# A change to a kernel

A Trainium2 kernel in raw Bass. Each change is traced through the code before it is run; then its result is given, and at the end why.

## The inputs

The reference program's inputs, by name, type and shape:

~~~text
L0_attn_hidden_states: float32 [8, 512, 128]
L0_attn_Wq: float32 [128, 256]
L0_attn_Wk: float32 [128, 256]
L0_attn_Wv: float32 [128, 128]
L0_attn_Wo: float32 [128, 128]
L0_ffn_Wg: float32 [128, 512]
L0_ffn_bg: float32 [512]
L0_ffn_Wu: float32 [128, 512]
L0_ffn_bu: float32 [512]
L0_ffn_Wd: float32 [512, 128]
L0_ffn_bd: float32 [128]
L0_ffn_Wq: float32 [128, 512]
L0_ffn_keys: float32 [4, 64, 2, 64]
L0_ffn_down_embed: float32 [512, 128]
L0_ffn_up_embed: float32 [512, 128]
L1_attn_norm1_w: float32 [128]
L1_attn_norm2_w: float32 [128]
L1_attn_in_proj_w: float32 [128, 512]
L1_attn_in_proj_b: float32 [512]
L1_attn_conv_w: float32 [256, 1, 3]
L1_attn_conv_b: float32 [256]
L1_attn_dt_w: float32 [256, 64]
L1_attn_dt_b: float32 [64]
L1_attn_bp_w: float32 [256, 64]
L1_attn_bp_b: float32 [64]
L1_attn_cp_w: float32 [256, 64]
L1_attn_cp_b: float32 [64]
L1_attn_s2i_w: float32 [64, 256]
L1_attn_s2i_b: float32 [256]
L1_attn_D_param: float32 [256]
L1_attn_out_w: float32 [256, 128]
L1_attn_out_b: float32 [128]
L1_attn_gate_w: float32 [128, 4]
L1_attn_gate_b: float32 [4]
L1_attn_e_w1: float32 [4, 128, 512]
L1_attn_e_b1: float32 [4, 512]
L1_attn_e_w2: float32 [4, 512, 128]
L1_attn_e_b2: float32 [4, 128]
L1_ffn_Wqkv: float32 [6, 128, 3072]
L1_ffn_q_scale: float32 [6, 64]
L1_ffn_k_scale: float32 [6, 64]
L1_ffn_Wo: float32 [6, 1024, 128]
L1_ffn_ln_g: float32 [6, 128]
L1_ffn_ln_b: float32 [6, 128]
L1_ffn_W1: float32 [6, 128, 682]
L1_ffn_b1: float32 [6, 682]
L1_ffn_W2: float32 [6, 341, 128]
L1_ffn_b2: float32 [6, 128]
~~~

## The kernel

This version passes the check below. Parts that the changes do not touch are left out, as marked.

~~~python
from contextlib import ExitStack
import numpy as np
import concourse.bass as bass
from concourse import mybir
from concourse.alu_op_type import AluOpType as ALU
ACT = mybir.ActivationFunctionType
F32 = mybir.dt.float32
F32R = mybir.dt.float32r
BF16 = mybir.dt.bfloat16
AX = mybir.AxisListType
P = 128
SEQS, SEQ = 8, 512
TILE = 128
TILES = SEQ // TILE
DEPTH = 6
HEADS, DH = 16, 64
HALF = DH // 2
WIN = 32
KEYS = 2 * WIN
WINDOWS = SEQ // WIN
# ... lines 21 to 25 left out
PAIRS = HEADS // 2
SIDES = 2
HS = HEADS // SIDES
PS = HS // 2
NS = SIDES * TILES
JOBS = 8
H_QK = 0
H_V = H_QK + JOBS * 2 * P
H_P = H_V + HEADS * DH
# ... lines 35 to 45 left out
class Turn:
    def __init__(self, layer, seq, per_layer):
        self.layer, self.seq, self.per_layer = layer, seq, per_layer
        self.first = isinstance(layer, int) and layer == 0 and seq == 0
    def value(self, per, n):
        return self.layer * (self.per_layer * per) + (self.seq * per + n)
class Signal:
# ... lines 53 to 57 left out
    def up(self):
        self.n += 1
        return self.sem, 1
    def nth(self, n, turn=0):
        if isinstance(turn, Turn):
            value = turn.value(self.per, n + self.primed)
        else:
            value = turn * self.per + (n + self.primed) if self.per else n
        assert not isinstance(value, int) or value > 0
        return self.sem, value
    def last(self, turn=0):
# ... lines 69 to 71 left out
def network(nc, xf, wh_dram, wt_dram, tab_dram, const, depth, seqs):
    with ExitStack() as ctx:
        def sb(name, shape, dt=F32):
            return ctx.enter_context(nc.sbuf_tensor("c_" + name, shape, dt))
        def sig(name, per=0, primed=0):
            return Signal(ctx.enter_context(nc.semaphore("c_" + name)), per, primed)
        ident, ones_mean, ones_head, col = const.ident, const.mean, const.head, const.col
# ... lines 79 to 91 left out
        QK = sb("QK", [P, SIDES, 2, PS, SEQ])
        VO = sb("VO", [P, SIDES, WINDOWS // 2, VR])
        VE = sb("VE", [P, SIDES, WINDOWS // 2 - 1, VR])
        OT = sb("OT", [P, PAIRS, 2, WINDOWS // 2, WIN])
# ... lines 96 to 98 left out
        Pb = sb("Pb", [P, 2, HS, KEYS])
        PTs = sb("PTs", [P, PS, TILE])
        x1s = sb("x1s", [P, 1 + SEQ])
        csq = sb("csq", [P, SEQ])
# ... lines 103 to 106 left out
        S = ctx.enter_context(nc.psum_tensor("c_S", [P, 2, 2, 512], F32))
        PA = ctx.enter_context(nc.psum_tensor("c_PA", [P, 512], F32))
        PB = ctx.enter_context(nc.psum_tensor("c_PB", [P, 512], F32))
# ... lines 110 to 124 left out
        projected = sig("projected", 2 * JOBS)
        squared = sig("squared", 2 * JOBS)
        prods = sig("prods", 2 * JOBS)
        added = sig("added", JOBS)
        summed = sig("summed", JOBS)
        logs = sig("logs", JOBS)
        rinvs = sig("rinvs", JOBS)
        rotated = sig("rotated", JOBS)
        finished = sig("finished", JOBS)
        perm = [sig(f"perm{j}", 128) for j in range(JOBS)]
        v_done = sig("v_done", NS)
        v_put = sig("v_put", NS)
        ve_in = [sig(f"ve_in{i}", 64) for i in range(4)]
        s_done = sig("s_done", NS)
        maxed = sig("maxed", NS)
        exps = sig("exps", NS)
        rs_ready = sig("rs_ready", NS)
        p_ready = sig("p_ready", NS)
        pt_done = sig("pt_done", NS)
        pt_copied = sig("pt_copied", NS)
        pv_done = sig("pv_done", NS)
        po_copied = sig("po_copied", NS)
# ... lines 147 to 150 left out
        var_done = sig("var_done", 1)
        lnv = sig("lnv", 1)
# ... lines 153 to 161 left out
        def back(n, d, now, prev):
            return (n - d, now) if n >= d else (n - d + NS, prev)
        def job(n, now, nxt):
            return (n - 2) % NS, nxt if n >= 2 else now
        def job_before(n, now, nxt):
            return (n - 3) % NS, nxt if n >= 3 else now
        def v_unit(n, now, nxt):
            return (n + 3) % NS, nxt if n >= 5 else now
# ... lines 170 to 173 left out
        def keys(w):
            return WIN * max(w - 1, 0)
        def turns(eng, step):
            def one(now, nxt, prev, new=None, fresh=False):
                for n in range(NS):
                    step(n, now, nxt, prev, new, fresh)
            def at(l, s):
                return Turn(l, s, seqs)
            for n in range(2, NS):
# ... lines 183 to 192 left out
            for n in range(NS):
                step(n, None, None, at(l, seqs - 1), None, False)
        with nc.Block() as block:
            @block.sync
            def _(sp):
                def heads_of(layer):
                    return wh_dram[bass.ds(layer, 1)].rearrange("a p c -> (a p) c") if not isinstance(layer, int) else wh_dram[layer]
                def permute(j, turn):
                    side, sub, kind = j // 4, j % 4 // 2, j % 2
                    sp.wait_ge(*finished.nth(j + 1, turn))
                    for c in range(2):
                        for r in range(2):
                            for half in range(2):
                                i, to = HALF * (2 * c + r), 64 * r + HALF * half
                                sp.dma_start(QK[to:to + HALF, side, kind, 2 * sub + c, :], F[i:i + HALF, kind, half, :]).then_inc(perm[j].sem, 16)
                def shift_values(side, part, turn):
                    v = 4 * side + 2 * part
                    sp.wait_ge(*v_put.nth(v + 2, turn))
                    lo, hi = (0, 3) if part == 0 else (3, 7)
                    for r in range(2):
                        a, b = slice(64 * r, 64 * r + WIN), slice(64 * r + WIN, 64 * r + KEYS)
                        sp.dma_start(VE[a, side, lo:hi, :], VO[b, side, lo:hi, :]).then_inc(ve_in[2 * side + part].sem, 16)
                        sp.dma_start(VE[b, side, lo:hi, :], VO[a, side, lo + 1:hi + 1, :]).then_inc(ve_in[2 * side + part].sem, 16)
# ... lines 216 to 219 left out
                def load_values(side, layer):
                    sp.dma_start(WV[:, side, :], heads_of(layer)[:, H_V + VS * side:H_V + VS * side + VS]).then_inc(wv_in[side].sem, 16)
                def load_scales(layer):
                    sp.dma_start(WN[:, :], heads_of(layer)[:, H_P:]).then_inc(wp_in.sem, 16)
                def load_tail(layer, lo, hi, done, *free):
                    w = wt_dram[bass.ds(layer, 1)].rearrange("a p c -> (a p) c") if not isinstance(layer, int) else wt_dram[layer]
                    for f in free:
                        sp.wait_ge(*f)
# ... lines 228 to 235 stand in the diff
                    if new is not None:
                        if n == 0:
                            load_scales(new)
                            load_piece(0, new)
# ... lines 240 to 258 left out
                for side in range(SIDES):
                    load_values(side, 0)
# ... lines 261 to 266 left out
            def _(pool):
                nc.gpsimd.memset(x1s[:, 0:1], 0.0).then_inc(*zeroed.up())
                def normalise(n, turn):
                    pool.wait_ge(*rs_ready.nth(n + 1, turn))
                    p = Pb[:, n % 2]
                    nc.gpsimd.tensor_tensor(p, p, rs[:, n % 2, :].unsqueeze(2).broadcast_to([P, HS, KEYS]), ALU.mult).then_inc(*p_ready.up())
                def add_squares(j, turn):
                    pool.wait_ge(*squared.nth(2 * j + 2, turn))
                    nc.gpsimd.tensor_tensor(sq[:, 0], sq[:, 0], sq[:, 1], ALU.add).then_inc(*added.up())
                def rotate(j, turn):
                    pool.wait_ge(*prods.nth(2 * j + 2, turn))
                    if j >= 2:
                        pool.wait_ge(*perm[j - 2].nth(128, turn))
                    elif not turn.first:
                        pool.wait_ge(*perm[j - 2 + JOBS].nth(0, turn))
# ... lines 282 to 289 stand in the diff
                        rotate(j, tj)
                turns(pool, step)
# ... lines 292 to 298 stand in the diff
                def inverse_norm(j, turn):
                    act.wait_ge(*summed.nth(j + 1, turn))
                    nc.scalar.activation(lnr[:, :], PD[:, :], ACT.Ln, bias=col["tiny"], scale=float(2 ** LN_SHIFT)).then_inc(*logs.up())
                    act.wait_ge(*logs.nth(j + 1, turn))
                    nc.scalar.activation(PD[:, :], lnr[:, :], ACT.Exp, bias=col["shift"], scale=-0.5).then_inc(*rinvs.up())
                def exp(n, turn):
                    act.wait_ge(*maxed.nth(n + 1, turn))
                    if n >= 2 or not turn.first:
                        act.wait_ge(*pt_done.nth(n - 1, turn))
                        act.wait_ge(*rs_ready.nth(n - 1, turn))
                    for i in range(HS):
                        c, r = i // 2, i % 2
                        e = nc.scalar.activation(Pb[:, n % 2, i, :], S[:, n % 2, r, c * KEYS:(c + 1) * KEYS], ACT.Exp,
                                                 bias=nb[:, n % 2, r * PS + c:r * PS + c + 1], scale=1.0, accum_out=sums[:, n % 2, i:i + 1])
                    e.then_inc(*exps.up())
                def out_copy(n, turn):
                    side, i = divmod(n, TILES)
# ... lines 316 to 333 stand in the diff
                    m = FCH[c][1]
                    act.wait_ge(*g_done.nth(c + 1, turn))
                    nc.scalar.activation(hh[0:m, c], PC[0:m, :], ACT.Copy).then_inc(*g_copied.up())
                def gates(turn):
                    act.wait_ge(*g_copied.nth(3, turn))
                    for c, (_, m) in enumerate(FCH):
# ... lines 340 to 366 stand in the diff
                turns(act, step)
            @block.tensor
            def _(pe):
                def proj(j, half, turn, bank):
                    c = H_QK + j * 2 * P + half * P
                    w, x = slice(c, c + P), turn.seq % 2
# ... lines 373 to 398 stand in the diff
                    for a in range(2):
                        for r in range(2):
                            mm = nc.tensor.matmul(PB[64 * r:64 * r + 64, a * VR:(a + 1) * VR], xf[:, at + KEYS * a:at + KEYS * a + KEYS],
                                                  WV[:, side, r * VR:(r + 1) * VR], start=True, stop=True)
                    mm.then_inc(*v_done.up())
                def scores(n, turn):
                    side, i = divmod(n, TILES)
                    if n >= 2 or not turn.first:
                        pe.wait_ge(*po_copied.nth(n - 1, turn))
                    if i == 0:
                        for j in range(4 * side, 4 * side + 4):
                            pe.wait_ge(*perm[j].nth(128, turn))
                    for r in range(2):
                        nc.tensor.matmul(S[:, n % 2, r, 0:PS * KEYS], const.identb, const.mask[i > 0], start=True, stop=False, skip_group_check=True)
                    for c in range(PS):
                        for b in range(4):
                            q0, k0 = i * TILE + WIN * b, keys(4 * i + b)
                            for r in range(2):
                                rows = slice(64 * r, 64 * r + 64)
                                mm = nc.tensor.matmul(S[WIN * b:WIN * b + WIN, n % 2, r, c * KEYS:(c + 1) * KEYS], QK[rows, side, 0, c, q0:q0 + WIN],
                                                      QK[rows, side, 1, c, k0:k0 + KEYS], start=False, stop=c == PS - 1, skip_group_check=True)
                    mm.then_inc(*s_done.up())
                def turn_probs(n, turn):
                    pe.wait_ge(*p_ready.nth(n + 1, turn))
                    for c in range(PS):
                        mm = nc.tensor.transpose(S[:, n % 2, 0, c * TILE:(c + 1) * TILE],
                                                 Pb[:, n % 2, 2 * c:2 * c + 2, :].rearrange("p r k -> p (r k)"), ident)
                    mm.then_inc(*pt_done.up())
                def values(n, turn):
                    side, i = divmod(n, TILES)
                    if i % 2 == 0:
                        pe.wait_ge(*ve_in[2 * side + i // 2].nth(64, turn))
                    pe.wait_ge(*pt_copied.nth(n + 1, turn))
                    pe.nop(nofuse=True)
                    for c in range(PS):
                        for b in range(4):
# ... lines 435 to 441 stand in the diff
                    if p == 0:
                        pe.wait_ge(wo_in.sem, turn.layer * 16 + 16)
                        pe.wait_ge(*layer_done.nth(0, turn))
                    pe.wait_ge(*po_copied.nth(TILES * (p // PS + 1), turn))
                    for e in range(2):
                        w = (T_X if e else T_O) + p * P
                        mm = nc.tensor.matmul(PC[:, 256 * e:256 * e + 256], WT[:, w:w + P], OT[:, p, e].rearrange("p j q -> p (j q)"),
                                              start=p == 0 and e == 0, stop=p == PAIRS - 1, skip_group_check=True)
                    mm.then_inc(*wo_done.up())
# ... lines 451 to 459 stand in the diff
                        pe.wait_ge(wf_in.sem, turn.layer * 16 + 16)
                        pe.wait_ge(*xn_ready.nth(1, turn))
                    else:
                        pe.wait_ge(*g_copied.nth(c, turn))
                    nc.tensor.matmul(PC[0:m, :], WT[:, T_1 + FF + f:T_1 + FF + f + m], xn[:, :], start=True, stop=True).then_inc(*g_done.up())
                def value(c, turn):
                    f, m = FCH[c]
                    if c == 0:
                        pe.wait_ge(*g_copied.nth(3, turn))
                    else:
                        pe.wait_ge(*h_ready.nth(c, turn))
                    nc.tensor.matmul(PC[0:m, :], WT[:, T_1 + f:T_1 + f + m], xn[:, :], start=True, stop=True).then_inc(*u_done.up())
                def outer(turn):
                    pe.wait_ge(*h_ready.nth(3, turn))
                    for c, (_, m) in enumerate(FCH):
                        mm = nc.tensor.matmul(PC[:, :], WT[0:m, T_2 + c * P:T_2 + (c + 1) * P], hh[0:m, c], start=c == 0, stop=c == 2,
                                              skip_group_check=True)
# ... lines 477 to 537 stand in the diff
                def shift(turn, now):
                    if now and not now.first:
                        dve.wait_ge(*layer_done.nth(-2, now))
                    src, x = xf[:, turn.seq * (SEQ + 1):turn.seq * (SEQ + 1) + SEQ], turn.seq % 2
                    nc.vector.tensor_copy(xh[:, x], src).then_inc(*shifted.up())
                    dve.wait_ge(*shifted.nth(1, turn))
                    nc.vector.tensor_tensor(xl[:, x], src, xh[:, x].bitcast(F32), ALU.subtract).then_inc(*shifted.up())
                def products(j, half, turn):
                    kind = j % 2
# ... lines 547 to 553 stand in the diff
                        dve.wait_ge(*rotated.nth(j - 1, turn))
                    nc.vector.scalar_tensor_tensor(out=tAB[:, kind, half], in0=bank[:, :].unsqueeze(1).broadcast_to([P, 2, SEQ]),
                                                   scalar=WP[:, 2 * kind + half:2 * kind + half + 1], in1=table, op0=ALU.mult, op1=ALU.mult)\
                        .then_inc(*prods.up())
# ... lines 558 to 562 left out
                def v_copy(v, turn):
                    side, i = divmod(v, TILES)
                    dve.wait_ge(*v_done.nth(v + 1, turn))
                    if i == 0 and not turn.first:
                        dve.wait_ge(*pv_done.nth(TILES * side + TILES - NS, turn))
                    nc.vector.tensor_copy(VO[:, side, 2 * i:2 * i + 2, :].rearrange("p j c -> p (j c)"), PB[:, :]).then_inc(*v_put.up())
                def row_max(n, turn):
                    dve.wait_ge(*s_done.nth(n + 1, turn))
                    nc.vector.tensor_reduce(nb[:, n % 2].rearrange("p (r c) -> p r c", r=2),
                                            S[:, n % 2, :, 0:PS * KEYS].rearrange("p r (c k) -> p r c k", c=PS),
                                            AX.X, ALU.max, negate=True).then_inc(*maxed.up())
                def inv_sum(n, turn):
                    dve.wait_ge(*exps.nth(n + 1, turn))
                    if n >= 2 or not turn.first:
                        dve.wait_ge(*p_ready.nth(n - 1, turn))
                    nc.vector.reciprocal(rs[:, n % 2], sums[:, n % 2]).then_inc(*rs_ready.up())
                def pt_copy(n, turn):
                    dve.wait_ge(*pt_done.nth(n + 1, turn))
                    if n or not turn.first:
                        dve.wait_ge(*pv_done.nth(n, turn))
                    nc.vector.tensor_copy(PTs[:, :, :].rearrange("p c q -> p (c q)"), S[:, n % 2, 0, :]).then_inc(*pt_copied.up())
                HALVES = ((slice(0, 64), 0), (slice(64, P), 1))
                def in_order(a):
                    return a.rearrange("p (e j q) -> p j e q", e=2, q=WIN)
                def residual(turn):
                    dve.wait_ge(*wo_done.nth(PAIRS, turn))
                    at = turn.seq * (SEQ + 1)
                    for rows, skew in HALVES:
                        nc.vector.tensor_tensor(x1s[rows, skew:skew + SEQ].rearrange("p (j e q) -> p j e q", e=2, q=WIN), in_order(PC[rows, :]),
                                                xf[rows, at + skew:at + skew + SEQ].rearrange("p (j e q) -> p j e q", e=2, q=WIN), ALU.add)\
                            .then_inc(*x1_ready.up())
                def scale(turn):
                    dve.wait_ge(*rstd_ready.nth(1, turn))
                    nc.vector.scalar_tensor_tensor(out=xn[:, :], in0=PC[:, :], scalar=par("g"), in1=rstd[:, :],
                                                   op0=ALU.mult, op1=ALU.mult).then_inc(*xnorm.up())
                    dve.wait_ge(*xnorm.nth(1, turn))
                    nc.vector.tensor_scalar(xn[:, :], xn[:, :], par("b"), None, ALU.add).then_inc(*xn_ready.up())
                def hidden(c, turn):
                    m = FCH[c][1]
                    dve.wait_ge(*u_done.nth(c + 1, turn))
                    dve.wait_ge(*gelus.nth(c + 1, turn))
                    nc.vector.scalar_tensor_tensor(out=hh[0:m, c], in0=PC[0:m, :], scalar=par("b1", c)[0:m, :],
                                                   in1=hh[0:m, c], op0=ALU.add, op1=ALU.mult).then_inc(*h_ready.up())
                def finish_turn(turn):
                    dve.wait_ge(*w2_done.nth(1, turn))
                    at = turn.seq * (SEQ + 1)
                    for rows, skew in HALVES:
                        nc.vector.scalar_tensor_tensor(out=xf[rows, at + skew:at + skew + SEQ], in0=PC[rows, :], scalar=par("b2")[rows, :],
                                                       in1=x1s[rows, skew:skew + SEQ], op0=ALU.add, op1=ALU.add).then_inc(*layer_done.up())
# ... lines 612 to 618 left out
                    nc.vector.tensor_copy(hi, w).then_inc(*split.up())
                    dve.wait_ge(*split.nth(2 * k + 1, Turn(layer, 0, 1)))
                    nc.vector.tensor_tensor(lo, w, hi.bitcast(F32), ALU.subtract).then_inc(*split.up())
                def step(n, now, nxt, prev, new, fresh):
# ... lines 623 to 655 stand in the diff
                        shift(nxt, now)
                    if new is not None:
                        for at, k in ((1, 0), (2, 1), (4, 2), (6, 3)):
                            if n == at:
# ... lines 660 to 689 left out
BIG = 1e30
# ... lines 691 to 694 left out
def level0(nc, x, w_dram, const, seqs):
    with ExitStack() as ctx:
        def sb(name, shape, dt=F32):
            return ctx.enter_context(nc.sbuf_tensor("a_" + name, shape, dt))
        def sig(name, per=0, primed=0):
            return Signal(ctx.enter_context(nc.semaphore("a_" + name)), per, primed)
        ident, ones_mean, ones_head, col = const.ident, const.mean, const.head, const.col
# ... lines 702 to 704 left out
        csq = sb("csq", [P, SEQ])
# ... lines 706 to 737 left out
        sgate = csq
# ... lines 739 to 748 left out
        squared = sig("squared", 1)
        var_done = sig("var_done", 1)
        lnv = sig("lnv", 1)
        rstd_ready = sig("rstd_ready", 1)
        xn_ready = sig("xn_ready", 1)
        job = sig("job", 25)
# ... lines 755 to 786 left out
        with nc.Block() as block:
# ... lines 788 to 791 left out
            def _(pool):
# ... lines 793 to 796 left out
                both = const.tri.unsqueeze(1).broadcast_to([P, 2, P])
                with pool.Fori(0, seqs) as turn:
                    masked.n = 0
                    for h in range(HEADS):
# ... lines 801 to 803 left out
                        nc.gpsimd.tensor_tensor(a, a, both, ALU.mult).then_inc(*masked.up())
                        nc.gpsimd.tensor_tensor(b, b, both, ALU.mult).then_inc(*masked.up())
                    masked.full()
            @block.scalar
            def _(act):
                nc.scalar.preload_act_table_set("natural_log_exp_and_others")
                act.wait_ge(*folded.nth(2))
                nc.scalar.activation(Wsim[:, 0:256], B[:, 0, 0:256], ACT.Copy).then_inc(*wsim_ready.up())
                nc.scalar.activation(Wsim[:, 256:512], B[:, 1, 0:256], ACT.Copy).then_inc(*wsim_ready.up())
                act.wait_ge(*ones_set.nth(5))
                def routing(t, turn):
# ... lines 815 to 817 left out
                    for h in range(4):
                        mm = nc.scalar.activation(E[:, h, :], D[:, h].rearrange("p a b -> p (a b)"), ACT.Exp, bias=nmax[:, h:h + 1])
                    mm.then_inc(*e_ready.up())
                def squares(turn):
                    act.wait_ge(*centred.nth(1, turn))
                    nc.scalar.activation(csq[:, :], cen[:, :], ACT.Square).then_inc(*squared.up())
                def root(turn):
                    act.wait_ge(*var_done.nth(1, turn))
                    nc.scalar.activation(csq[:, :], B[:, 1, :], ACT.Ln, bias=col["eps5"]).then_inc(*lnv.up())
                    act.wait_ge(*lnv.nth(1, turn))
                    nc.scalar.activation(rstd[:, :], csq[:, :], ACT.Exp, scale=-0.5).then_inc(*rstd_ready.up())
                def body(turn, following):
# ... lines 830 to 832 left out
                    for n, i in enumerate(for_act):
                        what, b = jobs[i]
                        act.wait_ge(*job.nth(i + 1, turn))
# ... lines 836 to 839 left out
                        elif what == "v":
                            nc.scalar.activation(V[:, :, :, 0:8].rearrange("p t h d -> p (t h) d"),
                                                 bank(i).rearrange("p (a d) -> p a d", d=8), ACT.Copy).then_inc(*act_out.up())
                        else:
                            if jobs[i - 2][0] in "qk":
                                act.wait_ge(*dve_out.nth(for_dve.index(i - 2) + 1, turn))
                            nc.scalar.activation(high[:, n % 2], bank(i), ACT.Copy).then_inc(*act_out.up())
                    def group_out(g):
                        act.wait_ge(*av_done.nth(4 * g + 4, turn))
                        nc.scalar.activation(U[:, g, :], B[:, 6 + g % 2, :], ACT.Identity, bias=W[:, A_EPS + g:A_EPS + g + 1]).then_inc(*u_ready.up())
                    for h in range(HEADS):
# ... lines 851 to 854 left out
                        nc.scalar.activation(AT[:, h % 2, :], B[:, s:s + 3, :].rearrange("p a b -> p (a b)")[:, 0:SPANS],
                                             ACT.Square, scale=0.25).then_inc(*weighed.up())
# ... lines 857 to 862 left out
                    for c in range(4):
                        act.wait_ge(*gate_done.nth(c + 1, turn))
                        nc.scalar.activation(gs[:, c, :], B[:, c, :], ACT.Silu, bias=W[:, A_BG + c:A_BG + c + 1]).then_inc(*gs_ready.up())
# ... lines 866 to 868 left out
                    def turned(t):
                        act.wait_ge(*mt_done.nth(t + 1, turn))
                        nc.scalar.activation(MT[:, :, t * TILE:(t + 1) * TILE],
                                             B[:, 4 + t % 2, :].rearrange("p (b t) -> p b t", b=4), ACT.Copy).then_inc(*mt_ready.up())
# ... lines 873 to 878 left out
                    nc.scalar.activation(sgate[:, :], B[:, 6, :], ACT.Silu, bias=W[:, A_BD:A_BD + 1]).then_inc(*gate_ready.up())
# ... lines 880 to 887 left out
            def _(pe):
                pe.wait_ge(w_in.sem, 16)
                for p in range(2):
                    r = slice(64 * p, 64 * p + 64)
# ... lines 892 to 896 left out
                def mean(turn):
                    nc.tensor.matmul(B[:, 0, :], ones_mean, x[:, bass.ds(turn * SEQ, SEQ)], start=True, stop=True).then_inc(*mean_done.up())
                def variance(turn):
                    pe.wait_ge(*squared.nth(1, turn))
                    nc.tensor.matmul(B[:, 1, :], ones_mean, csq[:, :], start=True, stop=True).then_inc(*var_done.up())
                def body(turn, following):
                    mine = (job, scored, av_done, gathered, den_done, gate_done, up_done, s_done, mt_done, ffn_done)
# ... lines 904 to 906 left out
                    for i, (what, b) in enumerate(jobs):
# ... lines 908 to 912 left out
                        tok = slice(b * TILE, (b + 1) * TILE)
# ... lines 914 to 916 left out
                        elif what == "v":
                            for t in range(TILES):
                                mm = nc.tensor.matmul(bank(i)[:, t * P:(t + 1) * P], xn[:, t * TILE:(t + 1) * TILE], W[:, A_V:A_V + P],
                                                      start=True, stop=True)
                        elif what == "sim":
# ... lines 922 to 924 left out
                        mm.then_inc(*job.up())
                    def head_scores(h):
# ... lines 927 to 931 left out
                        r = slice(64 * (h % 2), 64 * (h % 2) + 64)
                        flat = B[:, 3 * (h % 2):3 * (h % 2) + 3, :].rearrange("p a b -> p (a b)")
                        for i in range(TILES):
                            n = SEQ - i * TILE
# ... lines 936 to 961 left out
                    def up(c):
                        if c >= 2:
                            pe.wait_ge(*h_ready.nth(c - 1, turn))
                        nc.tensor.matmul(B[:, 4 + c % 2, :], W[:, A_U + c * P:A_U + (c + 1) * P], xn[:, :], start=True, stop=True).then_inc(*up_done.up())
# ... lines 966 to 1009 left out
            def _(dve):
# ... lines 1011 to 1067 left out
                def body(turn, following):
# ... lines 1069 to 1072 left out
                    for n, i in enumerate(for_dve):
                        what, b = jobs[i]
                        if what == "sim":
                            dve.wait_ge(*job.nth(i + 1, turn))
# ... lines 1077 to 1126 left out
STATES, EXPERTS, HID = 64, 4, 512
# ... lines 1128 to 1143 left out
def level1(nc, x, xf, s1, w_dram, const, seqs):
    with ExitStack() as ctx:
        def sb(name, shape, dt=F32):
            return ctx.enter_context(nc.sbuf_tensor("b_" + name, shape, dt))
        def sig(name, per=0, primed=0):
            return Signal(ctx.enter_context(nc.semaphore("b_" + name)), per, primed)
        ident, ones_mean, ones_head, col = const.ident, const.mean, const.head, const.col
        T = [P, SEQ]
        W = sb("W", [P, B_END])
        cen, csq, lns, rstd, xn, nr, h1 = (sb(n, T) for n in ("cen", "csq", "lns", "rstd", "xn", "nr", "h1"))
# ... lines 1154 to 1158 left out
        S = [STATES, SEQ]
# ... lines 1160 to 1212 left out
        with nc.Block() as block:
# ... lines 1214 to 1231 left out
            def _(act):
                nc.scalar.preload_act_table_set("natural_log_exp_and_others")
                act.wait_ge(w_in.sem, 16)
                with act.Fori(0, seqs) as turn:
# ... lines 1236 to 1238 left out
                    def inverse_root(out, ln_out, src, eps, n):
                        act.wait_ge(*sums.nth(n, turn))
                        nc.scalar.activation(ln_out, src, ACT.Ln, bias=eps).then_inc(*lnd.up())
                        act.wait_ge(*lnd.last(turn))
                        nc.scalar.activation(out, ln_out, ACT.Exp, scale=-0.5).then_inc(*inv.up())
                    act.wait_ge(*cen_ready.nth(1, turn))
                    nc.scalar.activation(csq[:, :], cen[:, :], ACT.Square).then_inc(*sq_ready.up())
                    inverse_root(rstd[:, :], lns[:, :], B[:, 1, :], col["eps5"], 2)
                    act.wait_ge(*xn_ready.nth(1, turn))
                    nc.scalar.activation(csq[:, :], xn[:, :], ACT.Square).then_inc(*sq_ready.up())
                    act.wait_ge(*inv.nth(1, turn))
                    inverse_root(nr[:, :], lns[:, :], B[:, 2, :], col["eps6"], 3)
                    for b in range(2):
                        act.wait_ge(*conv.nth(3 * b + 3, turn))
                        nc.scalar.activation(xm[:, b, :], ca[:, b, :], ACT.Silu, bias=par("convb", b)).then_inc(*xm_ready.up())
                    act.wait_ge(*dbc.nth(1, turn))
                    nc.scalar.activation(dt_[:, :], B[0:STATES, 0, :], ACT.Sigmoid, bias=par("dtb", 0, STATES)).then_inc(*dt_ready.up())
                    for b in range(2):
                        act.wait_ge(*in_done.nth(3 + b, turn))
                        nc.scalar.activation(sgt[:, b, :], B[:, 5 + b, :], ACT.Sigmoid, bias=par("inb", 2 + b)).then_inc(*gates.up())
# ... lines 1259 to 1267 left out
                    for k in range(NK):
# ... lines 1269 to 1271 left out
                        nc.scalar.activation(gl[:, k % 3, :], B[:, k % 3, :], ACT.Gelu, bias=par("b1", k)).then_inc(*gelus.up())
# ... lines 1273 to 1276 left out
            def _(pe):
                pe.wait_ge(w_in.sem, 16)
                with pe.Fori(0, seqs) as turn:
# ... lines 1280 to 1284 left out
                    nc.tensor.matmul(B[:, 0, :], ones_mean, x[:, bass.ds(turn * SEQ, SEQ)], start=True, stop=True).then_inc(*sums.up())
                    pe.wait_ge(*sq_ready.nth(1, turn))
                    nc.tensor.matmul(B[:, 1, :], ones_mean, csq[:, :], start=True, stop=True).then_inc(*sums.up())
                    pe.wait_ge(*sq_ready.nth(2, turn))
                    nc.tensor.matmul(B[:, 2, :], ones_mean, csq[:, :], start=True, stop=True).then_inc(*sums.up())
# ... lines 1290 to 1309 left out
                    nc.tensor.matmul(B[:, 0, :], ones_mean, x2sq[:, :], start=True, stop=True).then_inc(*sums.up())
# ... lines 1311 to 1315 left out
                    def hidden(k):
                        nc.tensor.matmul(B[:, k % 3, :], W[:, B_W1 + k * P:B_W1 + (k + 1) * P], h2[:, :], start=True, stop=True).then_inc(*hid.up())
# ... lines 1318 to 1342 left out
            def _(dve):
# ... lines 1344 to 1347 left out
                with dve.Fori(0, seqs) as turn:
# ... lines 1349 to 1403 left out
                    for t in range(TILES):
                        other = lg[:, t * EXPERTS:(t + 1) * EXPERTS].unsqueeze(1).broadcast_to([P, EXPERTS, EXPERTS])
                        own = lg[:, t * EXPERTS:(t + 1) * EXPERTS].unsqueeze(2).broadcast_to([P, EXPERTS, EXPERTS])
                        rows = slice(t * EXPERTS, (t + 1) * EXPERTS)
# ... lines 1408 to 1455 left out
        self.col = {n: c32[:, C_COL + i:C_COL + i + 1] for i, n in enumerate(COLS)}
# ... lines 1457 to 1468 left out
def result(nc, x_kept, s1_kept, xf, out_dram, seqs):
    with ExitStack() as ctx:
        def sb(name):
            return ctx.enter_context(nc.sbuf_tensor("d_" + name, [P, seqs * SEQ], F32))
# ... lines 1473 to 1502 left out
def program(nc, x_dram, wa, wb, wh, wt, tab, c32_dram, out_dram):
    with ExitStack() as ctx:
        def sb(name, shape, dt=F32, at=ctx):
            return at.enter_context(nc.sbuf_tensor(name, shape, dt))
# ... lines 1507 to 1532 left out
def rows(a):
# ... lines 1534 to 1574 left out
    before = np.tril(np.ones((EXPERTS, EXPERTS)), -1).reshape(1, -1)
# ... lines 1576 to 1589 left out
def pack_network(d):
    a = {n[7:]: v for n, v in d.items() if n.startswith("L1_ffn_")}
    H = np.zeros((DEPTH, P, H_END), np.float32)
    T = np.zeros((DEPTH, P, T_END), np.float32)
# ... lines 1594 to 1598 left out
    for i, s in enumerate((a["q_scale"], a["k_scale"])):
        for half in range(2):
            H[:, :, H_P + 2 * i + half] = np.tile(s[:, half * HALF:(half + 1) * HALF], (1, 4))
# ... lines 1602 to 1613 left out
def rotary_tables():
    f = np.float32
    half = np.arange(0, DH, 2, dtype=f)
# ... lines 1617 to 1620 left out
    scale = base[None, :] ** ((t - f(SEQ // 2)) / f(WIN // 2))[:, None]
# ... lines 1622 to 1626 left out
def constants():
# ... lines 1628 to 1637 left out
    first = np.where(p < WIN, k <= i, inner)
    for n, ok in enumerate((first, inner)):
        c[:, C_MASK + n * PS * KEYS:C_MASK + (n + 1) * PS * KEYS] = np.tile(np.where(ok, 0.0, -BIG), (1, PS))
# ... lines 1641 to 1669 left out
~~~

## The check

Each version is built for the chip and then run in the instruction-level simulator with its race detector on. The run must end, and the outputs must be finite and agree with the reference within bounds. A version can fail by a data race, a semaphore race, a deadlock, NaN or inf, wrong values, a read of memory that it has not written, or a refusal by the build. The simulator fills memory that was never written with NaN and refuses most reads of bytes that still belong to an earlier tile.

## Change 1, to the kernel above

~~~diff
--- before.py
+++ after.py
@@ -228,8 +228,8 @@
                     sp.dma_start(WT[:, lo:hi], w[:, lo:hi]).then_inc(done.sem, 16)
                 def step(n, now, nxt, prev, new, fresh):
                     jb, tb = job_before(n, now, nxt)
-                    v, tv = v_unit(n - 1, now, nxt) if n else (None, None)
-                    if n % 2 and tv:
+                    v, tv = v_unit(n, now, nxt)
+                    if v % 2 and tv:
                         shift_values(v // 4, v % 4 // 2, tv)
                     if tb:
                         permute(jb, tb)
@@ -282,8 +282,9 @@
                     nc.gpsimd.tensor_tensor(F[:, j % 2], tAB[:, j % 2, 0], tAB[:, j % 2, 1], ALU.add).then_inc(*rotated.up())
                 def step(n, now, nxt, prev, new, fresh):
                     j, tj = job(n, now, nxt)
-                    if tj:
-                        add_squares(j, tj)
+                    jb, tb = job_before(n, now, nxt)
+                    if tb:
+                        add_squares(jb, tb)
                     if now:
                         normalise(n, now)
                     if tj:
@@ -292,7 +293,7 @@
             @block.scalar
             def _(act):
                 def square(j, half, turn):
-                    act.wait_ge(*projected.nth(2 * j + half + 1, turn))
+                    act.wait_ge(*prods.nth(2 * j + half + 1, turn))
                     if j or not turn.first:
                         act.wait_ge(*(added if half else summed).nth(j, turn))
                     nc.scalar.activation(sq[:, half], (PB if half else PA)[:, :], ACT.Square).then_inc(*squared.up())
@@ -316,18 +317,14 @@
                     act.wait_ge(*pv_done.nth(n + 1, turn))
                     if i == 0 and not turn.first:
                         act.wait_ge(*wo_done.nth(PS * side + PS - PAIRS, turn))
-                    for r in range(2):
-                        for e in range(2):
-                            rows = slice(64 * (r ^ e), 64 * (r ^ e) + 64)
-                            mm = nc.scalar.activation(OT[rows, PS * side:PS * side + PS, e, 2 * i:2 * i + 2, :],
-                                                      S[rows, n % 2, r, :].rearrange("p (c j s q) -> p c j s q", c=PS, j=2, s=2)[:, :, :, e, :], ACT.Copy)
-                    mm.then_inc(*po_copied.up())
+                    nc.scalar.activation(OT[:, PS * side:PS * side + PS, :, 2 * i:2 * i + 2, :].rearrange("p c e j q -> p e c (j q)"),
+                                         S[:, n % 2, :, 0:PS * KEYS].rearrange("p e (c k) -> p e c k", c=PS), ACT.Copy).then_inc(*po_copied.up())
                 def norm_squares(turn):
                     act.wait_ge(*cen_done.nth(1, turn))
                     nc.scalar.activation(csq[:, :], PC[:, :], ACT.Square).then_inc(*csq_ready.up())
                 def norm_root(turn):
                     act.wait_ge(*var_done.nth(1, turn))
-                    nc.scalar.activation(csq[:, :], PA[:, :], ACT.Ln, bias=col["eps5"]).then_inc(*lnv.up())
+                    nc.scalar.activation(csq[:, :], S[:, 1, 1, :], ACT.Ln, bias=col["eps5"]).then_inc(*lnv.up())
                     act.wait_ge(*lnv.nth(1, turn))
                     nc.scalar.activation(rstd[:, :], csq[:, :], ACT.Exp, scale=-0.5).then_inc(*rstd_ready.up())
                 def gate_copy(c, turn):
@@ -340,27 +337,27 @@
                         nc.scalar.activation(hh[0:m, c], hh[0:m, c], ACT.Gelu, bias=par("b1", 3 + c)[0:m, :]).then_inc(*gelus.up())
                     nc.scalar.preload_act_table_set("natural_log_exp_and_others")
                 def step(n, now, nxt, prev, new, fresh):
-                    j, tj = job(n, now, nxt)
                     jb, tb = job_before(n, now, nxt)
                     m, tm = back(n, 1, now, prev)
-                    if prev and n == 3:
-                        norm_squares(prev)
-                    if prev and n in (4, 5):
-                        gate_copy({4: 0, 5: 2}[n], prev)
                     if tb:
-                        inverse_norm(jb, tb)
-                    if tj:
-                        square(j, 0, tj)
-                        square(j, 1, tj)
-                    if prev and n == 3:
-                        norm_root(prev)
+                        square(jb, 0, tb)
+                        square(jb, 1, tb)
                     if now:
                         exp(n, now)
-                    if prev and n == 4:
+                    if prev and n == 5:
                         gate_copy(1, prev)
                     if tm:
                         out_copy(m, tm)
+                    if tb:
+                        inverse_norm(jb, tb)
+                    if prev and n == 2:
+                        norm_squares(prev)
+                    if prev and n == 3:
+                        norm_root(prev)
+                    if prev and n == 4:
+                        gate_copy(0, prev)
                     if prev and n == 5:
+                        gate_copy(2, prev)
                         gates(prev)
                 nc.scalar.preload_act_table_set("natural_log_exp_and_others")
                 act.wait_ge(*zeroed.nth(1))
@@ -373,26 +370,31 @@
                     nc.tensor.matmul(bank[:, :], WH[:, w], xh[:, x], start=True, stop=False)
                     nc.tensor.matmul(bank[:, :], WL[:, w], xh[:, x], start=False, stop=False)
                     nc.tensor.matmul(bank[:, :], WH[:, w], xl[:, x], start=False, stop=True).then_inc(*projected.up())
-                def both(j, turn):
+                def first(j, turn):
                     if j == 0:
                         pe.wait_ge(*shifted.nth(2, turn))
                     if turn.seq == 0 and j % 2 == 0:
                         pe.wait_ge(*split.nth(j + 2, Turn(turn.layer, 0, 1)))
                     if j or not turn.first:
-                        pe.wait_ge(*prods.nth(2 * j, turn))
+                        pe.wait_ge(*squared.nth(2 * j - 1, turn))
                     proj(j, 0, turn, PA)
-                    if turn.first and 3 < j < 7:
-                        pe.wait_ge(*v_put.nth(j - 3, turn))
-                    elif not turn.first or j == 7:
-                        pe.wait_ge(*v_put.nth((j - 3) if j > 3 else (j + 5) - NS, turn))
+                def second(j, turn, v, tv):
+                    if tv:
+                        pe.wait_ge(*v_put.nth(v + 1, tv))
+                    elif j:
+                        pe.wait_ge(*squared.nth(2 * j, turn))
                     proj(j, 1, turn, PB)
                 def sumsq(j, turn):
                     pe.wait_ge(*added.nth(j + 1, turn))
                     if j or not turn.first:
                         pe.wait_ge(*finished.nth(j, turn))
                     nc.tensor.matmul(PD[:, :], ones_head, sq[:, 0], start=True, stop=True).then_inc(*summed.up())
-                def v_proj(v, turn):
+                def v_proj(v, turn, j, tj):
                     side, i = divmod(v, TILES)
+                    if tj:
+                        pe.wait_ge(*squared.nth(2 * j, tj))
+                    elif v == 5:
+                        pe.wait_ge(*squared.nth(2 * JOBS, turn))
                     if turn.seq == 0 and i == 0:
                         pe.wait_ge(wv_in[side].sem, turn.layer * 16 + 16)
                     at = turn.seq * (SEQ + 1) + i * TILE
@@ -435,7 +437,7 @@
                             v, k = window(4 * i + b)
                             for r in range(2):
                                 rows, out = slice(64 * r, 64 * r + 64), 64 * (r ^ b % 2)
-                                mm = nc.tensor.matmul(S[out:out + 64, n % 2, r, c * TILE + WIN * b:c * TILE + WIN * b + WIN],
+                                mm = nc.tensor.matmul(S[out:out + 64, n % 2, b % 2, c * KEYS + WIN * (b // 2):c * KEYS + WIN * (b // 2) + WIN],
                                                       v[rows, side, k, c * DH:(c + 1) * DH], PTs[rows, c, WIN * b:WIN * b + WIN], start=True, stop=True)
                     mm.then_inc(*pv_done.up())
                 def out_proj(p, turn):
@@ -451,9 +453,11 @@
                 def centre(turn):
                     pe.wait_ge(*x1_ready.nth(2, turn))
                     nc.tensor.matmul(PC[:, :], const.cen, x1s[:, 0:SEQ], start=True, stop=True).then_inc(*cen_done.up())
-                def variance(turn):
+                def variance(turn, now):
+                    if now:
+                        pe.wait_ge(*exps.nth(4, now))
                     pe.wait_ge(*csq_ready.nth(1, turn))
-                    nc.tensor.matmul(PA[:, :], ones_mean, csq[:, :], start=True, stop=True).then_inc(*var_done.up())
+                    nc.tensor.matmul(S[:, 1, 1, :], ones_mean, csq[:, :], start=True, stop=True).then_inc(*var_done.up())
                 def gate(c, turn):
                     f, m = FCH[c]
                     if c == 0:
@@ -477,61 +481,51 @@
                     mm.then_inc(*w2_done.up())
                 def step(n, now, nxt, prev, new, fresh):
                     j, tj = job(n, now, nxt)
+                    jb, tb = job_before(n, now, nxt)
                     v, tv = v_unit(n, now, nxt)
                     m, tm = back(n, 1, now, prev)
-                    if tj:
-                        both(j, tj)
                     if now:
                         scores(n, now)
                     if tm:
-                        turn_probs(m, tm)
+                        if prev and n == 4:
+                            pe.wait_ge(*lnv.nth(1, prev))
+                        values(m, tm)
+                    if tv:
+                        v_proj(v, tv, j, tj)
                     if prev:
-                        if n == 0:
-                            out_proj(0, prev)
-                        if n == 1:
-                            out_proj(3, prev)
-                        if n == 2:
-                            out_proj(6, prev)
-                            out_proj(7, prev)
-                        if n == 3:
-                            if tj:
-                                pe.wait_ge(*prods.nth(2 * j + 1, tj))
-                            variance(prev)
-                        if n == 4:
+                        if n < 2:
+                            out_proj(4 * n, prev)
+                            out_proj(4 * n + 1, prev)
+                        if n == 5:
                             gate(1, prev)
-                        if n == 7:
-                            value(2, prev)
-                    if tm:
-                        values(m, tm)
-                    if prev:
-                        if n == 0:
-                            out_proj(1, prev)
-                        if n == 1:
-                            out_proj(4, prev)
                         if n == 6:
                             value(0, prev)
                         if n == 7:
-                            outer(prev)
+                            value(2, prev)
                     if tj:
-                        sumsq(j, tj)
-                    if tv:
-                        if tj:
-                            pe.wait_ge(*prods.nth(2 * j + 2, tj))
-                        v_proj(v, tv)
+                        first(j, tj)
+                    if tb:
+                        sumsq(jb, tb)
+                    if tj:
+                        second(j, tj, v, tv)
                     if prev:
-                        if n == 0:
-                            out_proj(2, prev)
-                        if n == 1:
-                            out_proj(5, prev)
+                        if n < 2:
+                            out_proj(4 * n + 2, prev)
+                            out_proj(4 * n + 3, prev)
                         if n == 2:
                             centre(prev)
                         if n == 3:
+                            variance(prev, now)
+                        if n == 4:
                             gate(0, prev)
-                            pe.wait_ge(*lnv.nth(1, prev))
-                        if n == 4:
+                        if n == 5:
                             gate(2, prev)
-                        if n == 6:
-                            value(1, prev)
+                        if n == 7:
+                            outer(prev)
+                    if now:
+                        turn_probs(n, now)
+                    if prev and n == 6:
+                        value(1, prev)
                 turns(pe, step)
             @block.vector
             def _(dve):
@@ -547,7 +541,7 @@
                     bank, table = (PB, base[:, kind, 0:2]) if half else (PA, base[:, kind, 1:3])
                     if j == 0 and not half and turn.seq == 0:
                         dve.wait_ge(*scales.nth(1, Turn(turn.layer, 0, 1)))
-                    dve.wait_ge(*squared.nth(2 * j + half + 1, turn))
+                    dve.wait_ge(*projected.nth(2 * j + half + 1, turn))
                     if j >= 2:
                         dve.wait_ge(*rotated.nth(j - 1, turn))
                     elif not turn.first:
@@ -623,33 +617,32 @@
                     j, tj = job(n, now, nxt)
                     jb, tb = job_before(n, now, nxt)
                     v, tv = v_unit(n, now, nxt)
-                    m, tm = back(n, 1, now, prev)
                     if new is not None and n == 2:
                         take_scales(new)
+                    if now:
+                        row_max(n, now)
+                    if prev and n == 2:
+                        residual(prev)
+                    if prev and n == 4:
+                        scale(prev)
                     if prev and n == 7:
                         hidden(1, prev)
+                    if tv:
+                        v_copy(v, tv)
                     if tj:
                         products(j, 0, tj)
                     if now:
-                        row_max(n, now)
-                    if tm:
-                        pt_copy(m, tm)
-                    if prev and n == 2:
-                        residual(prev)
+                        inv_sum(n, now)
+                    if prev and n == 6:
+                        hidden(0, prev)
                     if prev and n == 7:
                         hidden(2, prev)
                     if tj:
                         products(j, 1, tj)
+                    if now:
+                        pt_copy(n, now)
                     if tb:
                         finish(jb, tb)
-                    if prev and n == 3:
-                        scale(prev)
-                    if now:
-                        inv_sum(n, now)
-                    if prev and n == 6:
-                        hidden(0, prev)
-                    if tv:
-                        v_copy(v, tv)
                     if prev and n == 7:
                         finish_turn(prev)
                     if nxt and now and n == 0:
~~~

### Trace

1. The hunks, in diff order.
 - Sync step: `shift_values` now runs in step n itself, for `v_unit(n)` (VO to VE, `ve_in`).
 - Pool: `add_squares` moves one step later, to `jb`.
 - ACT `square` waits `prods` instead of `projected` (PA, PB, `sq`).
 - `out_copy` becomes one ACTIVATE from S into OT.
 - `norm_root` reads S[:,1,1] instead of PA, and the ACT order changes.
 - PE: `both` splits into `first` (PA) and `second` (PB), and `v_proj` gains `squared` waits.
 - `values` writes bank `b % 2`, and `variance` writes S[:,1,1].
 - The PE step is reordered, with `turn_probs(n)` in step n.
 - DVE: `products` waits `projected`, and the step is reordered.

2. Sync shift. Old odd n used v = n+2. New v = n+3, taken when odd: n=0 gives v=3, side 0, part 1; n=6 gives v=1, part 0. The wait `v_put.nth(v + 2)`, with its local v = 4·side+2·part, equals 4 at n=0, the copy of v=3, which DVE makes in that same step. Could VE still be read for the previous turn? `v_copy` with i == 0 waits `pv_done.nth(TILES * side + TILES - NS)`, the whole side's values in the earlier turn, and VE is written only after `v_put`. Ordered.

3. PA. The chain is `first(j)`, then products on `projected(2j+1)`, then square on `prods(2j+1)`, then `first(j+1)` on `squared.nth(2(j+1)-1)` = 2j+1. For j=0 the value is -1 relative to the turn: job 7, half 0, of the turn before. Both readers precede the overwrite, and the two engines never read the bank together.

4. PB alternates between `second` and `v_proj`. Middle trip n=5: v=0, j=3. `v_proj` waits `squared(6)`, which is job 2 half 1, and `second(3)` waits `v_put(1)`. At n=2, j=0: `squared.nth(0, nxt)` is job 7 half 1 of the current turn. In the prologue, n=2 has j=0 and no tv, so nothing has used PB; n=3,4 wait `squared(2j)`.
   The last turn has tj None. v=5 waits `squared(16)`, but v=6 and v=7 get no direct wait. Can `v_proj(6)` overwrite PB under `v_copy(5)`? Before it in step 3, PE runs `values(2)`, which waits `pt_copied(3)`. That comes from `pt_copy(2)` in DVE step 2, after `v_copy(5)` in the same step. The Trainium skill states VectorE as strict FIFO, so once `pt_copy(2)` has completed the copy has finished reading. Step 4 gives v=7 the same cover.

5. `sq`. `square(jb,0)` waits `summed(jb)` and `square(jb,1)` waits `added(jb)`, both produced in step n-1. `add_squares(jb)` waits `squared(2jb+2)`, and `sumsq(jb)` waits `added(jb+1)`. No reader is left behind.

6. Layout of `values` and `out_copy`. For pair c and block b = 2j+e, the output sits at rows 64·(r^e), bank e, columns c·64 + 32·j. The largest column is 255, matching `0:PS * KEYS`. The new copy maps p, e, c, (j q) to OT[p, c, e, 2i+j, q]; j and q are contiguous because each j row has WIN elements. Old rows 64·(r^e) went to the same e. The values are equal. The access has three free dimensions and reads two banks, which the Trainium skill allows for a single instruction.

7. Can the two row tiles in `values` meet in PSUM? Row tile r used to own bank r; now both write bank e. For a fixed e, row half h is written only by r = h^e, so each bank × quadrant has one row tile. The Trainium skill measures the collision at bank × quadrant, though it also quotes a vendor statement that different row tiles may not share a bank at once. The measured condition is not met, but the quoted warning leaves some risk.

8. S reuse. `scores(n)` waits `po_copied(n-1)`, the copy of unit n-2, the same parity. `turn_probs(n)` waits `p_ready(n+1)`, so exp(n) and row_max(n) are over. `values(n)` waits `pt_copied(n+1)`. Each writer follows the last reader.

9. Variance in S[:,1,1]. In step 3 it waits `exps.nth(4, now)`, so unit 3's scores have been consumed. `turn_probs(3)` writes S[:,1,0], another bank. `values(3)` in step 4 writes bank 1 after `lnv.nth(1, prev)`, when the Ln has read it. In the drain there is no now; `out_proj(4)` already waited `po_copied(8)`, which covers unit 7's copy. The start flag opens no clash, as no accumulation is pending in that bank.

10. Deadlock, middle step. ACT squares need products from DVE step n-1, so `first(j)` and the PE `v_proj` proceed. DVE goes row_max, v_copy, products half 0, inv_sum (needs exp, after squares), products half 1 (needs `second`, which needs the earlier `v_copy`), then pt_copy (needs `turn_probs`, which needs normalise after inv_sum). Then finish: `inverse_norm(jb)` needs sumsq(jb), which precedes `second`. Pool runs add_squares, normalise, rotate, in that same direction. No cycle.

11. Tail work.
 - All out_proj finish in step 1, residual and centre in step 2, and ACT's `norm_squares` ends step 2.
 - Step 3: variance, then `norm_root`, which follows `inverse_norm(0)`, whose sumsq(0) precedes variance on PE.
 - Step 4: scale waits `rstd_ready`, gate(0) waits `xn_ready`, and gate_copy(0) follows.
 - Step 5: gate(1) waits copy 0, gate_copy(1) follows exp, gate(2) waits copy 1, then copy 2 and the gelus.
 - Step 6: value(0), hidden(0), value(1) after `turn_probs(6)`.
 - Step 7: hidden(1) precedes value(2); hidden(2) follows inv_sum and precedes products half 1; outer follows `second`, which needs only `v_copy`. `finish_turn` closes the chain.
 
 PC passes along in turn.

12. Layer boundary. `first` at seq 0 waits `split(j+2)`: j=2 at n=4 needs 4, given by piece 1 at DVE step 2. `take_scales` runs at n=2, before products(0) and after products(7) of step 1. Some sync loads are left out; the work that would free their buffers stays at its step or comes earlier, except where gate(0) moves from step 3 to 4.

13. Forecast: a pass. The riskiest new access is the variance product in S[:,1,1], closed by `pe.wait_ge(*exps.nth(4, now))` before and `pe.wait_ge(*lnv.nth(1, prev))` after. The remaining doubt is the shared bank of the two row tiles in `values`, and `v_proj(6)`'s indirect cover.

Verdict before the run: it passes the check (chance of passing: 78 in 100).

### Result

The version passed the check. It also gave the right result on a Trainium2 chip.

## Why change 1 passed

A near version failed with a data race:

~~~text
PsumBankConflict: PSUM bank conflict (core 0): PE WRITE(c_PB) and the earlier Activation READ(c_PB) both use PSUM bank 5, partitions 0-31, and nothing orders them: the earlier instruction is Activation instruction #6207 and engine PE is only synchronized with Activation instructions through #6203.
Prior Instruction I-9274 : ACT Activation wait:S[c_added]>=383 out=[dt.float32@c_sq_set+512:[[1024, 128], [1, 512]]] in=[dt.float32@c_PB_set:[[512, 128], [1, 512]], 0, 1, 0] func=ActivationFunctionType.Square  update:S[c_squared]++1
[cut]
~~~

From that version to this one:

~~~diff
--- before.py
+++ after.py
@@ -394,4 +394,6 @@
                     if tj:
                         pe.wait_ge(*squared.nth(2 * j, tj))
+                    elif v == 5:
+                        pe.wait_ge(*squared.nth(2 * JOBS, turn))
                     if turn.seq == 0 and i == 0:
                         pe.wait_ge(wv_in[side].sem, turn.layer * 16 + 16)
~~~

The weak place is PB in the last turn. The change reverses its readers: `square` now waits `prods`, so ACT reads PB last, one step after the product. For job 7 that is step n=2, where PE also runs `v_proj(5)` into PB. In other turns `pe.wait_ge(*squared.nth(2 * j, tj))` with j=0 of the next turn waits for that square. In the last turn `tj` is None, and only `elif v == 5:` with `squared.nth(2 * JOBS, turn)`, count 16 (job 7, half 1), does so.

The near version lacks those two lines. Its message names a `Square` of PB waiting `S[c_added]>=383`. 383 = 5·64 + 7·8 + 7, so it is job 7, half 1, of layer 5, sequence 7. The PE write is likely `v_proj(5)`; the message is cut. PE's earlier waits do not help: `values(1)` waits on a DVE copy, and `scores(2)` waits `po_copied(1)`, from ACT's step 1.

The deciding rule is in the message: both use PSUM bank 5, partitions 0-31, and nothing orders them. The Trainium skill's PSUM page says such an overlap of two engines raises an error on hardware. The near version's effect on a chip is not run.

`v_proj(6)` and `v_proj(7)` come later on PE and are covered by `pt_copied`.

The trace in hindsight. The forecast was right. Step 4 decided it: it named the last turn, `tj` None and `v=5 waits squared(16)`, though it spent its care on v=6, and step 13 called the variance product the riskiest access. Step 12 is false in "except where gate(0) moves from step 3 to 4": `gate(1)` and `gate(2)` also move, from step 4 to 5. That sentence also guessed about left-out sync loads. The result settles the doubts of step 13: the indirect cover of `v_proj(6)` satisfied the race detector, and the two row tiles in one bank of `values`, on different quadrants, gave the right result on the chip.

To carry over. When a change swaps which engine reads a PSUM bank last, check that every later writer of the bank waits on the new last reader, above all in the final turn where the usual wait is skipped because its next job is None.
